# A change to a kernel

A Trainium2 kernel in raw Bass. Each change is traced through the code before it is run; then its result is given, and at the end why.

## The inputs

From the reference program:

~~~python
kernel_name = 'mk_sandwich_d1_jaxref_r8_96b4a2'
~~~

The reference program's inputs, by name, type and shape:

~~~text
L0_attn_dense: float32 [4, 1024, 128]
L0_attn_adj_rows: int32 [16384]
L0_attn_adj_cols: int32 [16384]
L0_attn_adj_vals: float32 [16384]
L0_attn_wq: float32 [128, 32]
L0_attn_wk: float32 [128, 32]
L0_attn_wv_w: float32 [128, 128]
L0_attn_wv_b: float32 [128]
L0_attn_qkv_w: float32 [128, 1536]
L0_attn_out_w: float32 [512, 128]
L0_attn_out_b: float32 [128]
L0_attn_conv_w: float32 [8, 1, 33, 1]
L0_ffn_gate_w: float32 [8, 128]
L0_ffn_W1: float32 [8, 128, 512]
L0_ffn_b1: float32 [8, 512]
L0_ffn_W2: float32 [8, 512, 128]
L0_ffn_b2: float32 [8, 128]
L0_ffn_sW1: float32 [128, 512]
L0_ffn_sb1: float32 [512]
L0_ffn_sW2: float32 [512, 128]
L0_ffn_sb2: float32 [128]
~~~

## The kernel

This version passes the check below. Parts that the changes do not touch are left out, as marked.

~~~python
from contextlib import ExitStack
import concourse.bass as bass
from concourse import mybir
ALU = mybir.AluOpType
# ... lines 5 to 11 stand in the diff
LANDMARKS, PINV_ITERS, HEADS = 32, 6, 8
def spread(ap, axis, n):
    shape = list(ap.shape)
    shape[axis] = n
    return ap.broadcast_to(shape)
class Chain:
    def __init__(self, eng, sem, base=0):
        self.eng, self.sem, self.base, self.n = eng, sem, base, 0
    def mark(self, ins):
        self.n += 1
        return ins.then_inc(self.sem, 1)
    def wait(self):
        self.eng.wait_ge(self.sem, self.base + self.n)
    def done(self, ins):
        self.mark(ins)
        self.wait()
class Drained:
    def __init__(self, eng):
        self.eng = eng
    def mark(self, ins):
        return ins
    def wait(self):
        self.eng.drain()
    def done(self, ins):
        self.eng.drain()
def after(eng, sem, value):
    if not isinstance(value, int) or value > 0:
        eng.wait_ge(sem, value)
# ... lines 40 to 45 left out
def sandwich_kernel(nc, dense, rows, cols, vals, wq, wk, wv_w, wv_b, qkv_w, out_w, out_b, conv_w,
                    gate_w, W1, b1, W2, b2, sW1, sb1, sW2, sb2, out):
    B, N, D = dense.shape
    QK = wq.shape[1]
    E, _, F = W1.shape
    H, TAPS = HEADS, conv_w.shape[2]
    DH = qkv_w.shape[1] // 3 // H
    LM = LANDMARKS
    TB = N // P
    NT = B * TB
    FC = F // P
    K9 = E + 1
    CH = 4
    CW = CH * P
    WIN = P - (TAPS - 1)
# ... lines 61 to 66 stand in the diff
    assert N == 1 << LOG_N
    scores_dram = nc.dram_tensor("scores", (N * N, 1), F32)
    taps_dram = nc.dram_tensor("taps", (H, WIN + P - 1), F32)
    NTAP = WIN + P - 1
# ... lines 71 to 77 stand in the diff
            t = nc.alloc_sbuf_tensor_at(name, shape, dt, offset=o)
            o += -(-size // 32) * 32
            if offset is None:
                end[0] = o
            return t, o
        def own(name, shape, dt):
            return at(name, shape, dt)[0]
        x = own("x", [P, NT, P], F32)
        X = own("X", [P, NT, P], F32)
        xT = own("xT", [P, NT * P], F32)
        value = xT
        xg_at = end[0]
        xg = own("xg", [P, TB, P], F32)
        ident = own("ident", [P, P], F32)
        blockones = own("blockones", [P, P], F32)
        iota_row = own("iota_row", [P, P], F32)
        small = own("small", [P, 64], F32)
        colsT = own("colsT", [P, K9 * FC + 2 + 2 * E], F32)
        wv_sb = own("wv_sb", [P, P], F32)
        wvb_sb = own("wvb_sb", [P, P], F32)
        wqk_sb = own("wqk_sb", [P, 2, P], F32)
# ... lines 99 to 104 stand in the diff
        wsp, end1 = at("wsp", [P, K9, 4, F], F32R, base1)
        end[0] = end1
        o = base1
        YT, o = at("YT", [P, H, NWIN * WIN], F32, o)
        A1, o = at("A1", [P, TB, H * LM], F32, o)
        A1T, o = at("A1T", [P, G, N], F32, o)
        E3, o = at("E3", [P, G, N], F32, o)
        E3T, o = at("E3T", [P, TB, G * P], F32, o)
        assert o <= end1
        base2 = end1
        o = base2
# ... lines 116 to 125 left out
        encT, o = at("encT", [P, N], F32, o)
# ... lines 127 to 149 left out
        end_attention = o
        dstage, o = at("dstage", [P, 2, N], F32, base2)
        assert o <= base2 + 4 * (3 * H * DH * 2 + 4 * P), "the stage must end before VO"
        o = end_attention
        idx, o = at("idx", [P, EC], I32, o)
        gathered, o = at("gathered", [P, EC], F32, o)
        vals_sb, o = at("vals_sb", [P, EC], F32, o)
        rows_i, o = at("rows_i", [P, EC], I32, o)
# ... lines 158 to 167 stand in the diff
        rhs3, o2 = at("rhs3", [P, EC, 3, TB], BF16, o2)
        o = base2
        g32, o = at("g32", [P, FC, CW], F32, o)
        ghl, o = at("ghl", [P, 2, FC, 2, CW], F32R, o)
        x2hl, o = at("x2hl", [P, 2, 2, CW], F32R, o)
        x2T, o = at("x2T", [P, CW], F32, o)
        cb, o = at("cb", [P, 2, CW], F32, o)
# ... lines 175 to 184 left out
        guess, o = at("guess", [P, 2 * CH], I32, o)
        logit, o = at("logit", [P, CH, E], F32, o)
        top, o = at("top", [P, CH, 8], F32, o)
        topi, o = at("topi", [P, CH, 8], U32, o)
        topf, o = at("topf", [P, CH, 8], F32, o)
        gap, o = at("gap", [P, CH], F32, o)
        share, o = at("share", [P, 3, CH], F32, o)
        hot, o = at("hot", [P, 2, CH, E], F32, o)
        comb, o = at("comb", [P, CH, E], F32, o)
        c16, o = at("c16", [P, CH, 2 * E], F32R, o)
        cT_r, o = at("cT_r", [2 * E, 2, CW], F32R, o)
# ... lines 196 to 203 stand in the diff
            e3T_in_psum e3T_copied a1T_in_psum a1T_copied tT_in_psum tT_copied u_in_psum u_copied
# ... lines 205 to 216 stand in the diff
            return T * K9 + k
        HIGH_BY_ACT = 2
        def low_by_pool(k):
            return 1 if k in (5,) else 2
        mx3, neg3, sum3, rec3 = small[:, 0:2], small[:, 2:4], small[:, 4:6], small[:, 6:8]
        mx10, sum10 = small[:, 8:18], small[:, 18:28]
        lstat, lmax, inv_s, sprod = small[:, 28:30], small[:, 30:32], small[:, 32:33], small[:, 33:34]
# ... lines 224 to 226 left out
        EC0 = EC * 7 // 8
# ... lines 228 to 236 left out
        for stage in range(1, STAGES):
            a = 2 * stage - 2 if stage < 4 else stage + 2 if stage < 8 else 2 * stage - 6
            b_ = a + (1 if 4 <= stage < 8 else 2)
# ... lines 240 to 249 left out
        def _(sp):
            sp.dma_start(x[:, tiles_of(0), :], dense[0].rearrange("(t p) d -> p t d", p=P)).then_inc(s["x_loaded0"], 16)
            sp.dma_start(x[:, tiles_of(1), :], dense[1].rearrange("(t p) d -> p t d", p=P)).then_inc(s["x_loaded1"], 16)
            sp.dma_start(qkvw[:], qkv_w).then_inc(s["qkvw_loaded"], 16)
# ... lines 254 to 256 left out
            sp.dma_start(wo_sb[:], out_w.rearrange("(c p) n -> p c n", p=P)).then_inc(s["wo_loaded"], 16)
            sp.dma_start(taps_sb[:], conv_w[:, 0, :, 0]).then_inc(s["taps_loaded"], 16)
            sp.dma_start(rows_in[0:E * FC, :], b1.rearrange("e (c p) -> (e c) p", p=P)).then_inc(s["rows_in_loaded"], 16)
            sp.dma_start(rows_in[E * FC:K9 * FC, :], sb1.rearrange("(c p) -> c p", p=P)).then_inc(s["rows_in_loaded"], 16)
            sp.dma_start(rows_in[OUTB:OUTB + 1, :], out_b.rearrange("(a p) -> a p", a=1)).then_inc(s["rows_in_loaded"], 16)
            sp.dma_start(rows_in[SB2:SB2 + 1, :], sb2.rearrange("(a p) -> a p", a=1)).then_inc(s["rows_in_loaded"], 16)
            sp.dma_start(rows_in[GATE:GATE + E, :], gate_w).then_inc(s["rows_in_loaded"], 16)
            sp.dma_start(rows_in[B2:B2 + E, :], b2).then_inc(s["rows_in_loaded"], 16)
            sp.wait_ge(s["win_zeroed"], 2)
            sp.dma_start(xw[PAD:P, 0, :], dense[0, 0:P - PAD, :]).then_inc(s["win_loaded"], 16)
            inner = bass.AP(dense.tensor, dense.offset + (WIN - PAD) * D, [[D, P], [WIN * D, NWIN - 2], [1, D]])
            sp.dma_start(xw[:, 1:NWIN - 1, :], inner).then_inc(s["win_loaded"], 16)
            last = N - ((NWIN - 1) * WIN - PAD)
            sp.dma_start(xw[0:last, NWIN - 1, :], dense[0, N - last:N, :]).then_inc(s["win_loaded"], 16)
            sp.wait_ge(s["taps_padded"], 1)
            sp.dma_start(taps_dram[:, :], taps_pad[:]).then_inc(s["taps_stored"], 16)
            sp.wait_ge(s["taps_stored"], 16)
            sp.dma_start(band[:], bass.AP(taps_dram, 0, [[1, P], [NTAP, H], [1, WIN]]))\
                .then_inc(s["band_loaded"], 16)
            sp.dma_start(wqk_sb[:, 0, 0:QK], wq).then_inc(s["small_loaded"], 16)
            sp.dma_start(wqk_sb[:, 1, 0:QK], wk).then_inc(s["small_loaded"], 16)
# ... lines 278 to 299 stand in the diff
                    sp.wait_ge(s["fin_ready"], T + 1)
                    sp.dma_start(out[bass.ds(b, 1), half * CW:(half + 1) * CW, :].rearrange("b (t p) d -> p (b t) d", p=P),
                                 fin[:]).then_inc(s["out_stored"], 16)
            sp.wait_ge(s["out_stored"], 16 * NT // CH)
        @block.gpsimd
        def _(pool):
            ps = Chain(pool, s["pool_step"])
            ps.mark(pool.memset(ident[:], 0.0))
            ps.mark(pool.memset(blockones[:], 0.0))
            pool.memset(xw[:, 0, :], 0.0).then_inc(s["win_zeroed"], 1)
            pool.memset(xw[:, NWIN - 1, :], 0.0).then_inc(s["win_zeroed"], 1)
            ps.wait()
            pool.affine_select(out=ident[:], in_=ident[:], compare_op=ALU.not_equal, fill=1.0, base=0,
                               pattern=[[-1, P]], channel_multiplier=1).then_inc(s["ident_made"], 1)
            pool.wait_ge(s["win_zeroed"], 2)
            pool.wait_ge(s["ident_made"], 1)
            for q in range(P // LM):
                ps.done(pool.memset(blockones[q * LM:(q + 1) * LM, q * LM:(q + 1) * LM], 1.0))
# ... lines 318 to 323 stand in the diff
            for base in (0, -E):
                ps.done(pool.affine_select(out=selw, in_=selw, compare_op=ALU.not_equal, fill=1.0, base=base,
                                           pattern=[[-1, E], [0, P]], channel_multiplier=1))
            pool.tensor_copy(sel_r[:], selw).then_inc(s["ident_made"], 1)
            ps.done(pool.memset(flip[:], 0.0))
            pool.affine_select(out=flip[:], in_=flip[:], compare_op=ALU.not_equal, fill=1.0, base=1 - P,
                               pattern=[[1, P]], channel_multiplier=1).then_inc(s["ident_made"], 1)
            pool.wait_ge(s["landstats_ready"], 1)
            pool.partition_all_reduce(lmax, lstat, P, RED.max).then_inc(s["landstats_max"], 1)
            pool.wait_ge(s["idx_ready"], 1)
# ... lines 334 to 340 stand in the diff
            pool.wait_ge(s["araw_max"], 1)
            pool.partition_all_reduce(amx_all, amx, P, RED.max).then_inc(s["araw_maxed"], 1)
            pool.wait_ge(s["alpha_exped"], 1)
            pool.partition_all_reduce(asum_all, asum, P, RED.add).then_inc(s["alpha_summed"], 1)
            def weigh(T, slot):
                val = value[:, bass.ds(T * CW, CW)].rearrange("p (t d) -> p t d", t=CH)
                pool.tensor_tensor(xl[:], val, spread(alpha[:, slot * CH:(slot + 1) * CH].unsqueeze(2), 2, P), ALU.mult)\
                    .then_inc(s["xl_ready"], 1)
            def mix(T):
                enc = X[:, bass.ds(T * CH, CH), :]
                pool.drain()
                pool.tensor_tensor(yy[:], xl[:], enc, ALU.subtract)
                pool.drain()
                pool.wait_ge(s["sw_ready"], T + 1)
                pool.tensor_tensor(yy[:], yy[:], sw[:], ALU.mult)
                pool.drain()
                pool.tensor_tensor(yy[:], yy[:], enc, ALU.add).then_inc(s["mixed"], 1)
            def residual(T, slot):
                pool.drain()
                pool.tensor_tensor(x1[:, slot, :, :], yy[:], x[:, bass.ds(T * CH, CH), :], ALU.add)\
                    .then_inc(s["x1_ready"], 1)
            def last_residual(T, slot):
                pool.wait_ge(s["fin_normed"], T + 1)
                pool.tensor_tensor(fin[:], fin[:], x1[:, slot, :, :], ALU.add).then_inc(s["fin_ready"], 1)
            def expert_steps(T, slot, first, last):
                for k in range(K9):
# ... lines 367 to 369 left out
                    for f in range(low_by_pool(k)):
                        pool.wait_ge(s[f"high_done{f}"], m + 1)
                        pool.tensor_tensor(ghl[:, (slot + k) % 2, f, 1, :], g32[:, f, :], ghl[:, (slot + k) % 2, f, 0, :],
                                           ALU.subtract).then_inc(s[f"low_done{f}"], 1)
# ... lines 374 to 386 left out
            def add_expert(T, slot, k):
                pool.wait_ge(s["y_used"], step(T, k) + 1)
                after(pool, s["prod_added"], T * E + k - 1)
                pool.tensor_tensor(acc[:, slot, :], acc[:, slot, :], prod[:, k % 2, :], ALU.add).then_inc(s["prod_added"], 1)
# ... lines 391 to 395 left out
        def _(act):
            def std(k, n):
                act.wait_ge(s["var_ready"], k + 1)
                act.activation(rstd[:, 0:n], mv[:, 0:n, 1], ACT.Sqrt, bias=eps_sb[:, 0:1]).then_inc(s["std_ready"], 1)
            act.wait_ge(s["eps_made"], 2)
            std(0, TB)
            def xT_copy(g):
                act.wait_ge(s["xT_in_psum"], g + 1)
                act.copy(xT[:, g * CW:(g + 1) * CW], PS[:, 3 + g % 4, :]).then_inc(s["xT_copied"], 1)
# ... lines 405 to 407 left out
            for k in range(3):
                act.wait_ge(s["wT_in_psum"], k + 1)
                act.copy(wT[:, k, :, :], PS[:, k, :].rearrange("p (c n) -> p c n", c=4)).then_inc(s["wT_copied"], 1)
# ... lines 411 to 418 left out
            act.wait_ge(s["cols_in_psum"], 1)
            act.copy(colsT[:], PS[:, 7, 0:NCOL]).then_inc(s["cols_copied"], 1)
            act.wait_ge(s["ql_in_psum"], 1)
            act.activation(qlT[:], PS[:, 2, :].rearrange("p (c n) -> p c n", c=4), ACT.Copy,
                           scale=float(DH) ** -0.5 / (N // LM)).then_inc(s["ql_copied"], 1)
            act.wait_ge(s["ql_in_psum"], 2)
            act.activation(klT[:], PS[:, 7, :].rearrange("p (c n) -> p c n", c=4), ACT.Copy,
                           scale=1.0 / (N // LM)).then_inc(s["ql_copied"], 1)
# ... lines 427 to 431 left out
            act.copy(Gq[:, 1, :], PS[:, 1, H * LM:2 * H * LM]).then_inc(s["g_copied"], 1)
            for k in range(2):
                act.wait_ge(s["toep_in_psum"], k + 1)
                act.copy(toep[:, 4 * k:4 * k + 4, :], PS[:, (2, 7)[k], 0:4 * WIN].rearrange("p (h m) -> p h m", h=4))\
                    .then_inc(s["toep_copied"], 1)
# ... lines 437 to 454 left out
            def a1T_copy(n):
                act.wait_ge(s["a1T_in_psum"], n + 1)
                g, q = n // 2, n % 2
                act.copy(A1T[:, g, q * 512:(q + 1) * 512], PS[:, (2, 7)[n % 2], :]).then_inc(s["a1T_copied"], 1)
            for stage in range(STAGES):
                it, st = divmod(stage, 4)
                if st == 0:
                    act.wait_ge(s["pinv_p_in_psum"], it + 1)
                    act.copy(pT[:], PS[:, 1, 0:256].rearrange("p (g n) -> p g n", g=G)).then_inc(s["pT_copied"], 1)
                if st == 3:
                    act.wait_ge(s["pinv_z_in_psum"], it + 1)
# ... lines 466 to 479 left out
            act.copy(TT_sb[:], PS[:, 3, 0:G * P]).then_inc(s["tT_copied"], 1)
            act.wait_ge(s["n_in_psum"], 1)
            act.copy(N_sb[:], PS[:, 3, 0:G * P].rearrange("p (g n) -> p g n", g=G)).then_inc(s["n_copied"], 1)
            for n in range(4):
                act.wait_ge(s["qk_in_psum"], n + 1)
                act.copy(qkT[:, n // 2, (n % 2) * 512:(n % 2 + 1) * 512], PS[:, n, :]).then_inc(s["qk_copied"], 1)
            for n in range(NPIECE):
                act.wait_ge(s["scores_in_psum"], n + 1)
                r, c = n // 2, n % 2
                if r >= 2:
                    act.wait_ge(s[f"scores_stored{r % 2}"], 16 * (r // 2))
                act.activation(dstage[:, r % 2, c * 512:(c + 1) * 512], PS[:, 4 + n % 4, :], ACT.Copy,
                               scale=float(QK) ** -0.5).then_inc(s["scores_copied"], 1)
            for n in range(2):
# ... lines 494 to 502 stand in the diff
                act.wait_ge(s["xl_ready"], T + 1)
                act.activation(sw[:], xl[:], ACT.Tanh, scale=0.5).then_inc(s["th_done"], 1)
                act.wait_ge(s["th_done"], T + 1)
                act.activation(sw[:], sw[:], ACT.Square, scale=-0.5, bias=half_sb).then_inc(s["sw_ready"], 1)
            def x2T_copy(T):
                act.wait_ge(s["x2T_in_psum"], T + 1)
                act.copy(x2T[:], PS[:, 7, :]).then_inc(s["x2T_copied"], 1)
            def shares(T):
                act.wait_ge(s["gap_ready"], T + 1)
                act.activation(share[:, 0, :], gap[:], ACT.Tanh, scale=0.5).then_inc(s["share_ready"], 1)
            def cT_copy(T, slot):
                act.wait_ge(s["cT_in_psum"], T + 1)
                act.copy(cT_r[:, slot, :], PS[0:2 * E, 6, :]).then_inc(s["cT_copied"], 1)
            def expert_steps(T, slot, first, last):
                for k in range(K9):
# ... lines 518 to 521 left out
                    for f in range(FC):
                        act.wait_ge(s["h_in_psum"], m * FC + f + 1)
# ... lines 524 to 544 left out
            def cb_copy(T, k):
                act.wait_ge(s["cb_in_psum"], T * E + k)
                after(act, s["y_used"], step(T, k - 2) + 1 if k > 2 else step(T, 0))
                act.copy(cb[:, k % 2, :], PS[:, 6, :]).then_inc(s["cb_copied"], 1)
# ... lines 549 to 552 left out
        def _(dve):
            ds = Chain(dve, s["dve_step"])
            for k, eps in enumerate((EPS, 0.5)):
                dve.memset(eps_sb[:, k:k + 1], eps).then_inc(s["eps_made"], 1)
            ds.mark(dve.memset(taps_pad[:], 0.0))
            dve.memset(wqk_sb[:, :, QK:P], 0.0).then_inc(s["wqk_padded"], 1)
            def pad_taps():
                dve.wait_ge(s["taps_loaded"], 16)
                dve.tensor_copy(taps_pad[:, WIN - 1:WIN - 1 + TAPS], taps_sb[:, ::-1]).then_inc(s["taps_padded"], 1)
            norms = [0]
            def layernorm(src, dst, n, ready):
                for t in range(n):
                    ds.mark(dve.bn_stats(stats[:, t, :], src(t)))
                ds.wait()
                for t in range(n):
                    i = dve.bn_aggr(mv[:, t, :], stats[:, t, :])
                i.then_inc(s["var_ready"], 1)
                norms[0] += 1
                dve.wait_ge(s["std_ready"], norms[0])
# ... lines 572 to 578 left out
            def landmark_sums(b):
                dve.wait_ge(s["xT_copied"], 2 * (b + 1))
# ... lines 581 to 592 left out
            dve.wait_ge(s["ident_made"], 4)
# ... lines 594 to 598 left out
            dve.tensor_tensor(A2[:], ls, spread(mx10.unsqueeze(2), 2, LM), ALU.subtract).then_inc(s["lscores_read"], 1)
# ... lines 600 to 602 left out
            dve.tensor_tensor(A2[:], A2e[:], spread(mx10.unsqueeze(2), 2, LM), ALU.mult).then_inc(s["A2_ready"], 1)
# ... lines 604 to 613 left out
            dve.engine_nop().then_inc(s["landstats_ready"], 1)
# ... lines 615 to 619 left out
            dve.tensor_scalar(z[:], xTp, inv_s, None, ALU.mult).then_inc(s["z_ready"], 1)
            dve.tensor_copy(xT_bd[:], xTp).then_inc(s["z_ready"], 1)
            dve.tensor_scalar(zT[:], x_bd[:], inv_s, None, ALU.mult).then_inc(s["z_ready"], 1)
            def l3_maximum(g):
# ... lines 624 to 626 left out
                dve.tensor_scalar(neg3[:, g:g + 1], mx3[:, g:g + 1], -1.0, None, ALU.mult).then_inc(s["l3_max"], 1)
# ... lines 628 to 642 left out
            for stage in range(STAGES):
                it, st = divmod(stage, 4)
                if st < 3:
                    if st == 0:
                        dve.wait_ge(s["pinv_p_in_psum"], it + 1)
                        src = PS[:, 0, 0:256]
                    else:
                        dve.wait_ge(s["pinv_t2_in_psum"], 2 * it + st)
                        src = PS[:, 0, (st % 2) * 256:(st % 2) * 256 + 256]
# ... lines 652 to 654 left out
                else:
                    dve.wait_ge(s["pinv_z_in_psum"], it + 1)
# ... lines 657 to 665 left out
                if stage == 4:
                    dve.wait_ge(s["l3_exped"], G)
                    ds.done(dve.reciprocal(rec3, sum3))
            dve.wait_ge(s["u_in_psum"], 1)
            for g in range(G):
                dve.tensor_scalar(U_sb[:, g, :], PS[:, 4, g * P:(g + 1) * P], rec3[:, g:g + 1], None, ALU.mult)\
                    .then_inc(s["u_copied"], 1)
            for c in range(2):
                dve.wait_ge(s["xg_in_psum"], c + 1)
                dve.tensor_scalar(xgT[:, c * 512:(c + 1) * 512], PS[:, 5 + c, :], colsT[:, OUTB:OUTB + 1], None, ALU.add)\
                    .then_inc(s["xgT_ready"], 1)
# ... lines 677 to 689 stand in the diff
            for c in range(NT // CH):
                dve.wait_ge(s["value_in_psum"], c + 1)
# ... lines 692 to 712 stand in the diff
                ds.done(dve.tensor_tensor(rest[:, 0, e], gathered[:, e], parts[:, 0, e], ALU.subtract))
                ds.done(dve.tensor_copy(parts[:, 1, e], rest[:, 0, e]))
                ds.done(dve.tensor_tensor(rest[:, 1, e], rest[:, 0, e], parts[:, 1, e], ALU.subtract))
                ds.done(dve.tensor_copy(parts[:, 2, e], rest[:, 1, e]))
                for k in range(3):
                    dve.tensor_tensor(rhs3[:, e, k, :], oh8[:, e, :], spread(parts[:, k, e].unsqueeze(2), 2, TB), ALU.mult)\
                        .then_inc(s["rhs3_ready"], 1)
            dve.wait_ge(s["araw_in_psum"], 1)
            ds.done(dve.reduce_sum(araw, PS[:, 0, 0:3 * TB].rearrange("p (k t) -> p t k", k=3), AX))
            dve.reduce_max(amx, araw, AX).then_inc(s["araw_max"], 1)
            dve.wait_ge(s["araw_maxed"], 1)
            dve.tensor_scalar(aneg, amx_all, -1.0, None, ALU.mult).then_inc(s["alpha_neg"], 1)
# ... lines 725 to 731 stand in the diff
                ln.done(i)
                for t in range(CH):
                    i = dve.bn_aggr(mv4[:, half * CH + t, :], st6[:, t, :])
                ln.done(i)
            def rsqrt(eps0, eps1=None):
                halves = [h for h, e in enumerate((eps0, eps1)) if e is not None]
                cut = slice(halves[0] * CH, (halves[-1] + 1) * CH)
                v, r, t, u = (newton[:, i, cut] for i in range(4))
                for h in halves:
                    c = slice(h * CH, (h + 1) * CH)
                    i = dve.tensor_scalar(newton[:, 0, c], mv4[:, c, 1], (eps0, eps1)[h], None, ALU.add)
# ... lines 743 to 759 left out
            def result_moments(T):
                dve.wait_ge(s["accT_in_psum"], T + 1)
# ... lines 762 to 783 left out
            def route(T):
# ... lines 785 to 789 left out
                dve.tensor_tensor(gap[:], top[:, :, 1], top[:, :, 0], ALU.subtract).then_inc(s["gap_ready"], 1)
# ... lines 791 to 798 left out
            def combine(T):
# ... lines 800 to 806 left out
                dve.tensor_tensor(c16[:, :, E:2 * E], comb[:], c16[:, :, 0:E], ALU.subtract).then_inc(s["c16_ready"], 1)
            def split(T, slot, k):
                m = step(T, k)
                g = (slot + k) % 2
                for f in range(HIGH_BY_ACT, FC):
                    dve.wait_ge(s[f"gelu_done{f}"], m + 1)
                    if f == HIGH_BY_ACT:
                        after(dve, s["y_in_psum"], m - 1)
                    i = dve.tensor_copy(ghl[:, g, f, 0, :], g32[:, f, :])
                ln.done(i)
                for f in range(low_by_pool(k), FC):
                    if f < HIGH_BY_ACT:
                        dve.wait_ge(s[f"high_done{f}"], m + 1)
                    dve.tensor_tensor(ghl[:, g, f, 1, :], g32[:, f, :], ghl[:, g, f, 0, :], ALU.subtract)\
                        .then_inc(s[f"low_done{f}"], 1)
            def reduce_expert(T, slot, k):
                m = step(T, k)
                dve.wait_ge(s["y_in_psum"], m + 1)
                y = PS[:, 4 + (slot + k) % 2, :]
                if k == 0:
                    after(dve, s["accT_in_psum"], T - 1)
                    dve.tensor_scalar(acc[:, slot, :], y, colsT[:, SB2:SB2 + 1], None, ALU.add).then_inc(s["y_used"], 1)
                else:
                    dve.wait_ge(s["cb_copied"], T * E + k)
                    after(dve, s["prod_added"], T * E + k - 2)
                    dve.scalar_tensor_tensor(prod[:, k % 2, :], y, colsT[:, B2 + k - 1:B2 + k], cb[:, k % 2, :],
                                             ALU.add, ALU.mult).then_inc(s["y_used"], 1)
# ... lines 834 to 864 left out
            dve.wait_ge(s["alpha_ready"], 1)
            dve.tensor_tensor(xl[:], value[:, 0:CW].rearrange("p (t d) -> p t d", t=CH),
                              spread(alpha[:, 0:CH].unsqueeze(2), 2, P), ALU.mult).then_inc(s["xl_ready"], 1)
# ... lines 868 to 871 left out
            dve.tensor_tensor(yy[:], yy[:], X[:, 0:CH, :], ALU.add).then_inc(s["mixed"], 1)
# ... lines 873 to 877 left out
            dve.tensor_tensor(x1[:, 0, :, :], yy[:], x[:, 0:CH, :], ALU.add).then_inc(s["x1_ready"], 1)
# ... lines 879 to 889 left out
        def _(pe):
            pe.wait_ge(s["ident_made"], 1)
            def xT_group(g):
                pe.wait_ge(s["Xn_ready"], CH * (g + 1))
                if g >= 4:
                    pe.wait_ge(s["xT_copied"], g - 3)
# ... lines 896 to 918 left out
            pe.wait_ge(s["cols_copied"], 1)
# ... lines 920 to 952 left out
            pe.wait_ge(s["ident_made"], 2)
# ... lines 954 to 956 left out
            pe.wait_ge(s["band_loaded"], 16)
            pe.wait_ge(s["ident_made"], 5)
            for k in range(2):
                pe.matmul(PS[:, (2, 7)[k], 0:4 * WIN], flip[:], band[:, 4 * k:4 * k + 4, :], start=True, stop=True)\
                    .then_inc(s["toep_in_psum"], 1)
# ... lines 962 to 965 left out
            def conv_step(n):
                w, hh = n // 2, n % 2
                if n == 0:
                    pe.wait_ge(s["win_ready"], NWIN)
                    pe.wait_ge(s["toep_copied"], 2)
# ... lines 971 to 1014 left out
            for stage in range(STAGES):
                it, st = divmod(stage, 4)
                if st == 0:
                    if it:
                        pe.wait_ge(s["pinv_z_ready"], it)
                        pe.wait_ge(s["zT_copied"], it)
# ... lines 1021 to 1026 left out
                elif st < 3:
                    pe.wait_ge(s["pT_copied"], it + 1)
                    pe.wait_ge(s["pinv_t_ready"], 3 * it + st)
# ... lines 1030 to 1033 left out
                else:
                    pe.wait_ge(s["pinv_t_ready"], 3 * it + 3)
# ... lines 1036 to 1073 left out
            pe.wait_ge(s["small_loaded"], 64)
            pe.wait_ge(s["wqk_padded"], 1)
            for k in range(2):
                for c in range(2):
                    pe.wait_ge(s["encT_ready"], c + 1)
                    pe.matmul(PS[:, 2 * k + c, :], wqk_sb[:, k, :], encT[:, c * 512:(c + 1) * 512],
                              start=True, stop=True).then_inc(s["qk_in_psum"], 1)
            pe.wait_ge(s["qk_copied"], 4)
            for n in range(NPIECE):
                r, c = n // 2, n % 2
                if n >= 4:
# ... lines 1085 to 1090 stand in the diff
                m.then_inc(s["xgtok_in_psum"], 1)
            for c in range(NT // CH):
                pe.wait_ge(s["scores_copied"], NPIECE)
                if c >= 4:
                    pe.wait_ge(s["value_ready"], c - 3)
                for t in range(CH):
                    tile = c * CH + t
# ... lines 1098 to 1103 stand in the diff
                if j in (0, EC0):
                    pe.wait_ge(s["rhs3_ready"], 6 if j else 3)
                m = pe.matmul(PS[:, 0, 0:3 * TB], onehot[:, j, :], rhs3[:, j, :, :].rearrange("p k t -> p (k t)"),
                              start=(j == 0), stop=(j == EC - 1))
            m.then_inc(s["araw_in_psum"], 1)
            pe.wait_ge(s["ident_made"], 4)
            def x2_transposes(T):
                pe.wait_ge(s["x2_ready"], T + 1)
                after(pe, s["fin_ready"], T - 1)
                for t in range(CH):
                    m = pe.transpose(PS[:, 7, t * P:(t + 1) * P], yy[:, t, :], ident[:])
# ... lines 1115 to 1121 left out
            def c_transposes(T):
                pe.wait_ge(s["c16_ready"], T + 1)
                for t in range(CH):
                    m = pe.transpose(PS[0:2 * E, 6, t * P:(t + 1) * P], c16[:, t, :].bitcast(F32), ident[:])
                m.then_inc(s["cT_in_psum"], 1)
            def up(T, slot, k):
                w = k - 1 if k else E
                m = step(T, k)
                for f in range(FC):
# ... lines 1131 to 1134 left out
                    pe.matmul(PS[:, f, :], wsp[:, w, 1, cols_], x2hl[:, slot, 0, :], start=False, stop=True)\
                        .then_inc(s["h_in_psum"], 1)
            def down(T, slot, k):
# ... lines 1138 to 1148 left out
                i.then_inc(s["y_in_psum"], 1)
            def acc_transposes(T, slot):
                pe.wait_ge(s["prod_added"], T * E + E)
                for t in range(CH):
                    m = pe.transpose(PS[:, 7, t * P:(t + 1) * P], acc[:, slot, t * P:(t + 1) * P], ident[:])
                m.then_inc(s["accT_in_psum"], 1)
# ... lines 1155 to 1175 left out
            def spread_weights(T, slot, k):
                pe.wait_ge(s["cT_copied"], T + 1)
                after(pe, s["cb_copied"], T * E + k - 1)
                pe.matmul(PS[:, 6, :], sel_r[:, k - 1, :], cT_r[:, slot, :], start=True, stop=True)\
                    .then_inc(s["cb_in_psum"], 1)
# ... lines 1181 to 1205 left out
~~~

## The check

Each version is built for the chip and then run in the instruction-level simulator with its race detector on. The run must end, and the outputs must be finite and agree with the reference within bounds. A version can fail by a data race, a semaphore race, a deadlock, NaN or inf, wrong values, a read of memory that it has not written, or a refusal by the build. The simulator fills memory that was never written with NaN and refuses most reads of bytes that still belong to an earlier tile.

## Change 1, to the kernel above

~~~diff
--- before.py
+++ after.py
@@ -5,7 +5,7 @@
 ACT = mybir.ActivationFunctionType
 AX = mybir.AxisListType.X
 RED = bass.bass_isa.ReduceOp
-F32, F32R, BF16 = mybir.dt.float32, mybir.dt.float32r, mybir.dt.bfloat16
+F32, F32R, BF16, F16 = mybir.dt.float32, mybir.dt.float32r, mybir.dt.bfloat16, mybir.dt.float16
 I32, U32 = mybir.dt.int32, mybir.dt.uint32
 P = 128
 EPS = 1e-5
@@ -61,6 +61,9 @@
     NWIN = -(-N // WIN)
     PAD = (TAPS - 1) // 2
     EC = rows.shape[0] // P
+    KE = EC // 4
+    GE = 4
+    NG = KE // GE
     G = H * LM // P
     assert D == P and DH == 64 and LM == 32 and G == 2 and F == CW and B * LM == P and H == 8
     LOG_N = N.bit_length() - 1
@@ -71,7 +74,7 @@
     with ExitStack() as ctx:
         end = [16512]
         def at(name, shape, dt, offset=None):
-            size = 4 if dt != BF16 else 2
+            size = 4 if dt not in (BF16, F16) else 2
             for n in shape[1:]:
                 size *= n
             o = end[0] if offset is None else offset
@@ -99,6 +102,8 @@
         alpha = own("alpha", [P, TB], F32)
         sel_r = own("sel_r", [2 * E, E, P], F32R)
         eps_sb = own("eps_sb", [P, 2], F32)
+        iota_col = own("iota_col", [P, TB], F32)
+        ident_r = own("ident_r", [KE, KE], F32R)
         OUTB, SB2, GATE, B2 = K9 * FC, K9 * FC + 1, K9 * FC + 2, K9 * FC + 2 + E
         NCOL = B2 + E
         base1 = end[0]
@@ -158,10 +163,22 @@
         cols_i, o = at("cols_i", [P, EC], I32, o)
         r_i, o = at("r_i", [P, 2, EC], I32, o)
         r_f, o = at("r_f", [P, 2, EC], F32, o)
+        ek_i, o = at("ek_i", [KE, 2, P], I32, o)
+        ek_r, o = at("ek_r", [KE, 2, P], F32R, o)
+        ekrow_i, o = at("ekrow_i", [KE, 2, P], I32, o)
+        ekrow, o = at("ekrow", [KE, 3, P], F32, o)
+        assert o <= 229344, o
+        o = base1
+        oht, o = at("oht", [P, 2, 2, TB, GE * P], BF16, o)
+        qkp, o = at("qkp", [P, 3, TB, 2, QK], BF16, o)
+        bc16, o = at("bc16", [P, NG, 2, GE * P], F16, o)
+        qkrest, o = at("qkrest", [P, 2, 2, 2, QK], F32, o)
+        qkprod, o = at("qkprod", [P, GE, QK], F32, o)
+        assert o <= base1 + E * 4 * F * 4, "the shared expert's weights lie behind"
+        o = base2 + 2 * EC * (P + 4 * TB)
         rest, o = at("rest", [P, 2, EC], F32, o)
         parts, o = at("parts", [P, 3, EC], BF16, o)
-        assert o <= 229344, o
-        o = base2 + 18432
+        assert o + 4 * 4 * F <= end_attention
         wstage, o = at("wstage", [P, 2, 2, F], F32, o)
         onehot, o = at("onehot", [P, EC, P], BF16, end1)
         oh8, o2 = at("oh8", [P, EC, TB], BF16, end1 + 2 * EC * P)
@@ -196,8 +213,8 @@
         assert o <= 229344, o
         PS = ctx.enter_context(nc.psum_tensor("PS", [P, 8, 512], F32))
         names = """x_loaded0 x_loaded1 x_loaded2 x_loaded3 win_zeroed win_loaded qkvw_loaded wo_loaded taps_loaded rows_in_loaded edges_loaded
-            small_loaded taps_padded taps_stored band_loaded toep_in_psum toep_copied ident_made pool_step dve_step act_step
-            cI_made Xn_ready win_ready xT_in_psum xT_copied cols_in_psum cols_copied wT_in_psum wT_copied
+            small_loaded taps_padded taps_stored band_loaded toep_in_psum toep_copied ident_made pool_step dve_step
+            Xn_ready win_ready xT_in_psum xT_copied cols_in_psum cols_copied wT_in_psum wT_copied
             vo_in_psum vo_copied lm_summed ql_in_psum ql_copied lscores_in_psum lscores_read A2_exped A2_ready
             xbd_ready xbdT_in_psum colsum_in_psum landstats_ready landstats_max z_ready g_in_psum g_copied
             l3_in_psum l3_max l3_exped l1_in_psum l1_shifted l1_exped l1_ready conv_in_psum conv_copied
@@ -205,12 +222,12 @@
             pinv_p_in_psum pT_copied pinv_t_ready pinv_t2_in_psum pinv_z_in_psum pinv_z_ready zT_copied
             n_in_psum n_copied xg_in_psum xgT_ready encT_ready qk_in_psum qk_copied scores_in_psum
             scores_copied scores_stored0 scores_stored1 xgtok_in_psum xgtok_copied idx_ready gathered0 gathered1 onehot_ready
-            rhs3_ready araw_in_psum araw_max araw_maxed alpha_neg alpha_exped alpha_summed alpha_ready wqk_padded
+            rhs3_ready araw_in_psum araw_max araw_maxed alpha_neg alpha_exped alpha_summed alpha_ready wqk_padded ek_ready ekT_in_psum ekT_copied qkt_in_psum qkp_split qkp_ready bc_in_psum bc_copied oht_ready pairs_in_psum q_picked dots_done
             value_in_psum value_ready enc_ready wstage_loaded0 wstage_loaded1 w_high w_low
             xl_ready th_done sw_ready mixed mix_normed x1_ready fin_normed x2_ready x2T_in_psum x2T_copied x2_split logits_in_psum gap_ready share_ready
-            c16_ready cT_in_psum cT_copied h_in_psum gelu_done0 gelu_done1 gelu_done2 gelu_done3
-            high_done0 high_done1 high_done2 high_done3 low_done0 low_done1 low_done2 low_done3 cb_in_psum cb_copied
-            y_in_psum y_used prod_added acc_ready accT_in_psum fin_ready out_stored var_ready std_ready eps_made""".split()
+            c16_ready cT_in_psum cT_copied h_in_psum gelu_done2 gelu_done3
+            high_done0 high_done1 low_done0 low_done1 low_done2 low_done3 cb_in_psum cb_copied
+            y_in_psum y_used prod_added accT_in_psum fin_ready out_stored var_ready std_ready eps_made""".split()
         s = {n: ctx.enter_context(nc.semaphore(n)) for n in names}
         half_sb = eps_sb[:, 1:2]
         def step(T, k):
@@ -278,22 +295,25 @@
             sp.dma_start(wv_sb[:], wv_w).then_inc(s["small_loaded"], 16)
             sp.dma_start(wvb_sb[:], wv_b.partition_broadcast(P)).then_inc(s["small_loaded"], 16)
             for dst, src in ((rows_i, rows), (cols_i, cols), (vals_sb, vals)):
-                sp.dma_start(dst[:], src.rearrange("(p j) -> p j", p=P)).then_inc(s["edges_loaded"], 16)
+                sp.dma_start(dst[:, KE:EC], src[KE * P:EC * P].rearrange("(p j) -> p j", p=P))\
+                    .then_inc(s["edges_loaded"], 16)
+            for dst, src in ((ek_i[:, 0, :], rows), (ek_i[:, 1, :], cols), (ekrow[:, 2, :], vals)):
+                sp.dma_start(dst, src[0:KE * P].rearrange("(k p) -> k p", p=P)).then_inc(s["edges_loaded"], 16)
             for r in range(TB):
                 sp.wait_ge(s["scores_copied"], 2 * r + 2)
                 sp.dma_start(bass.AP(scores_dram, r * P * N, [[N, P], [1, N]]), dstage[:, r % 2, :])\
                     .then_inc(s[f"scores_stored{r % 2}"], 16)
-            for e in range(K9):
-                w1 = W1[e] if e < E else sW1
-                w2 = W2[e] if e < E else sW2
-                if e >= 2:
-                    sp.wait_ge(s["w_low"], 2 * (e - 1))
+            for n in range(K9):
+                w1 = W1[n - 1] if n else sW1
+                w2 = W2[n - 1] if n else sW2
+                if n >= 2:
+                    sp.wait_ge(s["w_low"], 2 * (n - 1))
                 else:
                     sp.wait_ge(s["xgtok_copied"], 2)
                     sp.wait_ge(s["scores_copied"], NPIECE)
-                sp.dma_start(wstage[:, e % 2, 0, :], w1).then_inc(s[f"wstage_loaded{e % 2}"], 16)
-                sp.dma_start(wstage[:, e % 2, 1, :].rearrange("p (c h) -> p c h", c=FC),
-                             w2.rearrange("(c p) h -> p c h", p=P)).then_inc(s[f"wstage_loaded{e % 2}"], 16)
+                sp.dma_start(wstage[:, n % 2, 0, :], w1).then_inc(s[f"wstage_loaded{n % 2}"], 16)
+                sp.dma_start(wstage[:, n % 2, 1, :].rearrange("p (c h) -> p c h", c=FC),
+                             w2.rearrange("(c p) h -> p c h", p=P)).then_inc(s[f"wstage_loaded{n % 2}"], 16)
             with sp.Fori(0, B) as b:
                 for half in range(2):
                     T = b * 2 + half
@@ -318,6 +338,8 @@
             pool.drain().then_inc(s["ident_made"], 1)
             pool.iota(iota_row[:], pattern=[[1, P]], base=0, channel_multiplier=0,
                       allow_small_or_imprecise_dtypes=True).then_inc(s["ident_made"], 1)
+            ps.done(pool.iota(iota_col[:], pattern=[[P, TB]], base=0, channel_multiplier=1,
+                              allow_small_or_imprecise_dtypes=True))
             pool.wait_ge(s["ident_made"], 3)
             selw = E3[0:2 * E, 0, :].rearrange("k (e p) -> k e p", e=E)
             ps.done(pool.memset(selw, 0.0))
@@ -334,7 +356,7 @@
             for k in range(2):
                 pool.wait_ge(s[f"scores_stored{k}"], 16 * TB // 2)
             table = scores_dram.ap()
-            for j in range(EC):
+            for j in range(KE, EC):
                 pool.indirect_dma_start(gathered[:, j:j + 1], None, table,
                                         bass.IndirectOffsetOnAxis(ap=idx[:, j:j + 1], axis=0))\
                     .then_inc(s["gathered0" if j < EC0 else "gathered1"], 16)
@@ -494,9 +516,19 @@
                 act.wait_ge(s["xgtok_in_psum"], n + 1)
                 act.copy(xg[:, 4 * n:4 * n + 4, :], PS[:, n, :].rearrange("p (t d) -> p t d", t=4))\
                     .then_inc(s["xgtok_copied"], 1)
-            for e in range(K9):
-                act.wait_ge(s[f"wstage_loaded{e % 2}"], 32 * (e // 2 + 1))
-                act.copy(wsp[:, e, 0:4:2, :], wstage[:, e % 2, :, :]).then_inc(s["w_high"], 1)
+            for n in range(2 * NG):
+                act.wait_ge(s["bc_in_psum"], n + 1)
+                act.copy(bc16[:, n // 2, :, (n % 2) * 2 * P:(n % 2 + 1) * 2 * P].rearrange("p a (c e) -> p c a e", c=2),
+                         PS[:, 2 + n % 2, :].rearrange("p (c a e) -> p c a e", c=2, a=2)).then_inc(s["bc_copied"], 1)
+            for n in range(K9):
+                if n == 1:
+                    for g in range(NG):
+                        act.wait_ge(s["pairs_in_psum"], g + 1)
+                        act.activation(qkrest[:, g % 2].rearrange("p t a d -> p (t a d)"), PS[:, 4 + 2 * (g % 2), 0:GE * QK],
+                                       ACT.Copy, scale=float(QK) ** -0.5).then_inc(s["q_picked"], 1)
+                    act.wait_ge(s["dots_done"], NG)
+                act.wait_ge(s[f"wstage_loaded{n % 2}"], 32 * (n // 2 + 1))
+                act.copy(wsp[:, n - 1 if n else E, 0:4:2, :], wstage[:, n % 2, :, :]).then_inc(s["w_high"], 1)
             act.wait_ge(s["alpha_neg"], 1)
             act.activation(aexp, araw, ACT.Exp, bias=aneg, accum_out=asum).then_inc(s["alpha_exped"], 1)
             def gate(T):
@@ -677,13 +709,35 @@
                 dve.wait_ge(s["xgT_ready"], c + 1)
                 dve.tensor_tensor(encT[:, c * 512:(c + 1) * 512], xgT[:, c * 512:(c + 1) * 512],
                                   xT[:, c * 512:(c + 1) * 512], ALU.add).then_inc(s["encT_ready"], 1)
-            dve.wait_ge(s["edges_loaded"], 48)
-            ds.done(dve.tensor_scalar(r_i[:, 0, :], rows_i[:], LOG_N, None, ALU.logical_shift_left))
-            dve.tensor_tensor(idx[:], r_i[:, 0, :], cols_i[:], ALU.add).then_inc(s["idx_ready"], 1)
+            dve.wait_ge(s["edges_loaded"], 96)
+            e = slice(KE, EC)
+            ds.done(dve.tensor_scalar(r_i[:, 0, e], rows_i[:, e], LOG_N, None, ALU.logical_shift_left))
+            dve.tensor_tensor(idx[:, e], r_i[:, 0, e], cols_i[:, e], ALU.add).then_inc(s["idx_ready"], 1)
             dve.wait_ge(s["idx_ready"], 1)
-            ds.mark(dve.tensor_scalar(r_i[:, 0, :], rows_i[:], P - 1, None, ALU.bitwise_and))
-            ds.done(dve.tensor_scalar(r_i[:, 1, :], rows_i[:], P.bit_length() - 1, None, ALU.logical_shift_right))
-            ds.done(dve.tensor_copy(r_f[:], r_i[:]))
+            for dst, src in ((r_i[:, :, e], rows_i[:, e]), (ekrow_i, ek_i[:, 0, :])):
+                ds.mark(dve.tensor_scalar(dst[:, 0, :], src, P - 1, None, ALU.bitwise_and))
+                ds.done(dve.tensor_scalar(dst[:, 1, :], src, P.bit_length() - 1, None, ALU.logical_shift_right))
+            ds.mark(dve.tensor_copy(r_f[:, :, e], r_i[:, :, e]))
+            ds.mark(dve.tensor_copy(ident_r[:], ident[0:KE, 0:KE]))
+            ds.mark(dve.tensor_copy(ek_r[:], ek_i[:]))
+            ds.done(dve.tensor_copy(ekrow[:, 0:2, :], ekrow_i[:]))
+            dve.engine_nop().then_inc(s["ek_ready"], 1)
+            for n in range(TB // 2):
+                dve.wait_ge(s["qkt_in_psum"], n + 1)
+                if n:
+                    dve.wait_ge(s["qkp_ready"], n)
+                src = PS[:, n, 0:4 * QK].rearrange("p (t a d) -> p t a d", t=2, a=2)
+                dst = qkp[:, :, 2 * n:2 * n + 2, :, :]
+                ds.done(dve.tensor_copy(dst[:, 0], src))
+                dve.tensor_tensor(qkrest[:, 0], src, dst[:, 0], ALU.subtract).then_inc(s["qkp_split"], 1)
+                dve.wait_ge(s["qkp_split"], n + 1)
+                ds.done(dve.tensor_copy(dst[:, 1], qkrest[:, 0]))
+                ds.done(dve.tensor_tensor(qkrest[:, 1], qkrest[:, 0], dst[:, 1], ALU.subtract))
+                dve.tensor_copy(dst[:, 2], qkrest[:, 1]).then_inc(s["qkp_ready"], 1)
+            dve.wait_ge(s["ekT_in_psum"], 1)
+            ds.mark(dve.tensor_copy(r_f[:, :, 0:KE], PS[:, 0, 4 * QK:4 * QK + 2 * KE].rearrange("p (a k) -> p a k", a=2)))
+            ds.done(dve.tensor_copy(vals_sb[:, 0:KE], PS[:, 0, 4 * QK + 2 * KE:4 * QK + 3 * KE]))
+            dve.engine_nop().then_inc(s["ekT_copied"], 1)
             dve.wait_ge(s["xgtok_copied"], 2)
             for b in range(B):
                 dve.tensor_tensor(X[:, tiles_of(b), :], X[:, tiles_of(b), :], xg[:], ALU.add).then_inc(s["enc_ready"], 1)
@@ -692,21 +746,49 @@
                 dve.tensor_tensor(value[:, c * CW:(c + 1) * CW].rearrange("p (t d) -> p t d", t=CH),
                                   PS[:, 4 + c % 4, :].rearrange("p (t d) -> p t d", t=CH),
                                   spread(wvb_sb[:].unsqueeze(1), 1, CH), ALU.add).then_inc(s["value_ready"], 1)
-            for e in range(K9):
-                dve.wait_ge(s["w_high"], e + 1)
+            ln = Drained(dve)
+            def pick(g, slot):
+                for kind in range(2):
+                    for t in range(TB):
+                        i = dve.tensor_scalar(oht[:, slot, kind, t:t + 1, :], bc16[:, bass.ds(g, 1), kind, :],
+                                              iota_col[:, t:t + 1], None, ALU.is_equal)
+                i.then_inc(s["oht_ready"], 1)
+            def dots(g, slot):
+                dve.wait_ge(s["q_picked"], g + 1)
+                ln.done(dve.tensor_tensor(qkprod[:], qkrest[:, slot].rearrange("p t a d -> p (t a) d"),
+                                          PS[:, 5 + 2 * slot, 0:GE * QK].rearrange("p (c d) -> p c d", c=GE), ALU.mult)
+                        .then_inc(s["dots_done"], 1))
+                dve.reduce_sum(gathered[:, bass.ds(g * GE, GE)], qkprod[:], AX)
+                dve.drain()
+            QUARTER = EC // 4
+            def row_onehots(q):
+                j = bass.ds(q * QUARTER, QUARTER)
+                dve.tensor_tensor(onehot[:, j, :], spread(iota_row[:].unsqueeze(1), 1, QUARTER),
+                                  spread(r_f[:, 0, j].unsqueeze(2), 2, P), ALU.is_equal).then_inc(s["onehot_ready"], 1)
+            dve.wait_ge(s["bc_copied"], 4)
+            pick(0, 0)
+            pick(1, 1)
+            dve.wait_ge(s["bc_copied"], 2 * NG)
+            for k in range(2):
+                dve.wait_ge(s[f"scores_stored{k}"], 16 * TB // 2)
+            with dve.Fori(0, NG // 2 - 1) as it:
+                for slot in range(2):
+                    dots(it * 2 + slot, slot)
+                    pick(it * 2 + slot + 2, slot)
+                row_onehots(it)
+            dots(NG - 2, 0)
+            dots(NG - 1, 1)
+            row_onehots(NG // 2 - 1)
+            for n in range(K9):
+                dve.wait_ge(s["w_high"], n + 1)
+                w = n - 1 if n else E
                 for k in range(2):
-                    dve.tensor_tensor(wsp[:, e, 2 * k + 1, :], wstage[:, e % 2, k, :], wsp[:, e, 2 * k, :], ALU.subtract)\
+                    dve.tensor_tensor(wsp[:, w, 2 * k + 1, :], wstage[:, n % 2, k, :], wsp[:, w, 2 * k, :], ALU.subtract)\
                         .then_inc(s["w_low"], 1)
-            dve.wait_ge(s["w_low"], 2 * K9)
-            for q in range(4):
-                a, b_ = q * EC // 4, (q + 1) * EC // 4
-                oh = dve.tensor_tensor(onehot[:, a:b_, :], spread(iota_row[:].unsqueeze(1), 1, EC // 4),
-                                       spread(r_f[:, 0, a:b_].unsqueeze(2), 2, P), ALU.is_equal)
-                oh.then_inc(s["onehot_ready"], 1)
             ds.done(dve.tensor_tensor(oh8[:], spread(iota_row[:, 0:TB].unsqueeze(1), 1, EC),
                                       spread(r_f[:, 1, :].unsqueeze(2), 2, TB), ALU.is_equal))
             for half, (a, b_) in enumerate(((0, EC0), (EC0, EC))):
-                dve.wait_ge(s[f"gathered{half}"], 16 * (b_ - a))
+                dve.wait_ge(s[f"gathered{half}"], 16 * (b_ - max(a, KE)))
                 e = slice(a, b_)
                 ds.done(dve.tensor_tensor(gathered[:, e], gathered[:, e], vals_sb[:, e], ALU.mult))
                 ds.done(dve.tensor_copy(parts[:, 0, e], gathered[:, e]))
@@ -725,7 +807,6 @@
             dve.wait_ge(s["alpha_summed"], 1)
             ds.done(dve.reciprocal(arec, asum_all))
             dve.tensor_scalar(alpha[:], aexp, arec, None, ALU.mult).then_inc(s["alpha_ready"], 1)
-            ln = Drained(dve)
             def moments(src, half):
                 for t in range(CH):
                     i = dve.bn_stats(st6[:, t, :], src[:, t, :])
@@ -1085,6 +1166,26 @@
                     pe.wait_ge(s["scores_copied"], n - 3)
                 pe.matmul(PS[:, 4 + n % 4, :], qkT[:, 0, r * P:(r + 1) * P], qkT[:, 1, c * 512:(c + 1) * 512],
                           start=True, stop=True).then_inc(s["scores_in_psum"], 1)
+            for n in range(TB // 2):
+                for t in range(2):
+                    m = pe.matmul(PS[:, n, t * 2 * QK:(t + 1) * 2 * QK], encT[:, (2 * n + t) * P:(2 * n + t + 1) * P],
+                                  wqk_sb[:, :, 0:QK], start=True, stop=True)
+                m.then_inc(s["qkt_in_psum"], 1)
+            pe.wait_ge(s["ek_ready"], 1)
+            for k in range(3):
+                m = pe.transpose(PS[:, 0, 4 * QK + k * KE:4 * QK + (k + 1) * KE], ekrow[:, k, :], ident[0:KE, 0:KE])
+            m.then_inc(s["ekT_in_psum"], 1)
+            for n in range(2 * NG):
+                if n < 2:
+                    pe.wait_ge(s["qkp_split"], TB // 2 - 1 + n)
+                else:
+                    pe.wait_ge(s["bc_copied"], n - 1)
+                for c in range(2):
+                    k = 2 * n + c
+                    m = pe.matmul(PS[:, 2 + n % 2, c * 2 * P:(c + 1) * 2 * P], spread(ident_r[:, k:k + 1], 1, P), ek_r[:],
+                                  start=True, stop=True)
+                m.then_inc(s["bc_in_psum"], 1)
+            pe.wait_ge(s["ekT_copied"], 1)
             for n in range(2):
                 for t in range(4):
                     m = pe.transpose(PS[:, n, t * P:(t + 1) * P], xgT[:, (4 * n + t) * P:(4 * n + t + 1) * P], ident[:])
@@ -1098,6 +1199,24 @@
                     m = pe.matmul(PS[:, 4 + c % 4, t * P:(t + 1) * P], xT[:, tile * P:(tile + 1) * P], wv_sb[:],
                                   start=True, stop=True)
                 m.then_inc(s["value_in_psum"], 1)
+            def pairs(g, slot):
+                pe.wait_ge(s["oht_ready"], g + 1)
+                after(pe, s["dots_done"], g - 1)
+                for c in range(GE):
+                    for kind in range(2):
+                        for t in range(TB):
+                            for part in range(3):
+                                m = pe.matmul(PS[:, 4 + 2 * slot + kind, c * QK:(c + 1) * QK],
+                                              oht[:, slot, kind, t, c * P:(c + 1) * P], qkp[:, part, t, kind, :],
+                                              start=(t == 0 and part == 0), stop=(t == TB - 1 and part == 2))
+                m.then_inc(s["pairs_in_psum"], 1)
+            pe.wait_ge(s["qkp_ready"], TB // 2)
+            pe.wait_ge(s["value_ready"], NT // CH)
+            pairs(0, 0)
+            pairs(1, 1)
+            with pe.Fori(0, NG // 2 - 1) as it:
+                for slot in range(2):
+                    pairs(it * 2 + slot + 2, slot)
             pe.wait_ge(s["onehot_ready"], 4)
             pe.wait_ge(s["xgtok_copied"], 2)
             for j in range(EC):
~~~

### Trace

1. Hunks, in the diff's order.
 - Header: adds F16, `KE = EC // 4`, `GE = 4`, `NG = KE // GE`; `at` sizes F16 at 2 bytes.
 - SBUF: adds `iota_col`, `ident_r`, `ek_i`, `ek_r`, `ekrow_i`, `ekrow`; puts `oht`, `qkp`, `bc16`, `qkrest`, `qkprod` over `wsp`; moves `rest`, `parts`, `wstage`.
 - Semaphores: adds `ek_ready` to `dots_done`, drops some names.
 - SP: splits the edge loads, and loads the shared expert's weights first.
 - Pool: adds an iota into `iota_col`; gathers only j from KE to EC.
 - ACT: after the `xg` copies, 2*NG copies of banks 2 and 3 into `bc16`; within the weight loop, NG copies of banks 4 and 6.
 - DVE: index preparation, the split of `qkp` from banks 0 to 3, the ekT copy from bank 0, `pick`/`dots`/`row_onehots`, new weight order; the wait on `w_low` is removed.
 - PE: before the `xgT` transposes, qkt matmuls, ekT transposes and bc matmuls; after the value matmuls, `pairs`.

2. Constants. `row_onehots(it)` runs for NG//2-1 trips plus `row_onehots(NG // 2 - 1)`, and PE waits `onehot_ready` 4, so NG//2 = 4, NG = 8, KE = 32, EC = 128. With N = 1024, TB = 8. B*LM == P gives B = 4, so NT = 32. Bank 0 must hold 4*QK + 3*KE words, so QK is at most 104.

3. Edge loads. Three DMAs plus three DMAs, 16 each, give 96, and DVE waits 96. Gathers 32..111 give 80 increments by 16 on `gathered0`; DVE waits 16*(112-32) = 1280. `gathered1` gets 16 gathers, 256. Columns 0..31 are written by `reduce_sum` at g*4 for g = 0..7. The counts close.

4. Space over `wsp`, taking QK = 64: `oht` 2*2*8*512*2 = 32768, `qkp` 6144, `bc16` 8*2*512*2 = 16384, `qkrest` 2048, `qkprod` 1024, total 58368 against 65536. It closes. Behind base2: onehot 32768 + oh8 2048 + rhs3 6144 = 40960, equal to 2*128*(128+32), where `rest` starts. `wstage` spans 42752 to 50944 and no longer overlaps `onehot`, which is why the `w_low` wait could go. The total against 229344 cannot be formed, since the attention lines are left out.

5. Is `iota_col` complete before DVE reads it? Pool's `ps.done` waits for it before `sel_r` raises `ident_made` to 4, and DVE has waited `ident_made` 4. Closed.

6. Legality of the bc matmul: K = 32, stationary `spread(ident_r[:, k:k+1], 1, P)` [32, 128], moving `ek_r` [32, 256], both F32R, output 256 columns of one bank. Each output row is ek[k, :], integers below 1024, exact in fp16. The ACT copy pairs [c, a, e] with `p a (c e)`; shapes agree. Nothing is wrong in the data.

7. PE's new order is, in text: qkt (banks 0..3), `pe.wait_ge(s["ek_ready"], 1)`, ekT transposes into bank 0, the bc loop for n in 0..15, `pe.wait_ge(s["ekT_copied"], 1)`, and only then the `xgT` transposes with `m.then_inc(s["xgtok_in_psum"], 1)`.
 Bank 0 first: does DVE finish reading columns 0..4*QK before the ekT transposes write the same bank? `ek_ready` is raised before DVE's split loop, so PE's transposes are ordered after nothing that DVE reads from bank 0. The Trainium skill's PSUM page says that TensorE writing while VectorE reads one bank and quadrant collides even at disjoint columns. The first split reads (a copy and a subtract of 4*QK elements) race against three further qkt groups, so an overlap is possible but depends on timing.

8. bc loop on PE. n = 0 waits `qkp_split` 3, n = 1 waits `qkp_split` 4; both come from DVE's split loop, whose waits are `qkt_in_psum` 1..4 and its own `qkp_split`, `qkp_ready` and `dve_step`; these pass. After n = 0 and n = 1, `bc_in_psum` = 2. n = 2 executes `pe.wait_ge(s["bc_copied"], 1)`.

9. Who raises `bc_copied`? Only ACT, in the new loop `act.wait_ge(s["bc_in_psum"], n + 1)` ... `.then_inc(s["bc_copied"], 1)`. Where does ACT stand? Its text order is: scores copies (n over NPIECE), then `for n in range(2): act.wait_ge(s["xgtok_in_psum"], n + 1)` with the copy to `xg`, and then the bc loop. ACT therefore needs `xgtok_in_psum` >= 1 before its first bc copy.

10. Who raises `xgtok_in_psum`? The PE transposes, which follow all sixteen bc steps. At that point:
 - PE: at bc n = 2, waits `bc_copied` >= 1, value 0.
 - ACT: waits `xgtok_in_psum` >= 1, value 0.
 The loop n over 2*NG = 16 surely reaches n = 2. Can a queue go past a blocked wait? The skill lets PE pull only LDWEIGHTS ahead while matmuls stay in program order, and ACT is strict FIFO. The context lines around both insertions are printed without a gap, so no hidden line can stand between. The cycle stands on every schedule.

11. The other engines then stop as well: DVE copies ekT, raises `ekT_copied`, and waits `xgtok_copied` 2; SP waits `xgtok_copied` 2 before the weights. Neither can release ACT or PE.

12. Remaining places, briefly. `pairs(g)` for g = 2 waits `dots_done` 1, so banks 4 and 5 and `qkrest` slot 0 are free; ACT inherits this through `pairs_in_psum`. `pick(2, 0)` follows `q_picked` 1, so PE has read `oht` slot 0. ACT at weight n = 1 waits `dots_done` 8 before writing over `oht`; the write over `qkprod` (weight index 7) comes later, behind `w_low`. `row_onehots` follows both `scores_stored` waits of 64, so `dstage` is free. These close.

13. Ranking. The bank 0 overlap of step 7 is met earlier in time but is only possible. The wait cycle between PE at bc n = 2 and ACT at its first `xgtok_in_psum` wait is certain. The forecast is that the run stops there without ending.

Verdict before the run: it deadlocks (chance of passing: 3 in 100).

### Result

The version failed with a data race.

~~~text
PsumBankConflict: PSUM bank conflict (core 0): DVE READ(PS) and the earlier PE WRITE(PS) both use PSUM bank 0, partitions 0-31, and nothing orders them: the earlier instruction is PE instruction #329 and engine DVE is only synchronized with PE instructions through #320.
Prior Instruction I-4464 :  PE Matmult out=[dt.float32@PS_set+192:[[4096, 128], [1, 32]]] in=[dt.float32@ident_53_set:[[128, 32], [1, 32]], dt.float32@ekrow_117_set+256:[[384, 32], [1, 128]]] start_tensor_calc=True stop_tensor_calc=True is_transpose=True tile_size=(32, 128) tile_position=(0, 0)  update:S[ekT_in_psum]++1
Current Instruction I-2587 : DVE TensorCopy wait:S[qkt_in_psum]>=1 out=[dt.bfloat16@qkp_119_set:[[1536, 128], [1, 128]]] in=[dt.float32@PS_set:[[4096, 128], [1, 128]]]  update:S[dve_step]++1
Prior Instruction Traceback:
  File 
~~~

## Trying a fix

Step 7 found this: PE #329 is the third ekT transpose, with QK = 32, against DVE's first split copy of bank 0, synchronized only through #320. PE must wait `qkp_split` 1. Steps 8 to 10's cycle also needs mending: ACT's bc loop must precede its `xg` copies.

~~~diff
--- before.py
+++ after.py
@@ -513,12 +513,12 @@
                 act.activation(dstage[:, r % 2, c * 512:(c + 1) * 512], PS[:, 4 + n % 4, :], ACT.Copy,
                                scale=float(QK) ** -0.5).then_inc(s["scores_copied"], 1)
+            for n in range(2 * NG):
+                act.wait_ge(s["bc_in_psum"], n + 1)
+                act.copy(bc16[:, n // 2, :, (n % 2) * 2 * P:(n % 2 + 1) * 2 * P].rearrange("p a (c e) -> p c a e", c=2),
+                         PS[:, 2 + n % 2, :].rearrange("p (c a e) -> p c a e", c=2, a=2)).then_inc(s["bc_copied"], 1)
             for n in range(2):
                 act.wait_ge(s["xgtok_in_psum"], n + 1)
                 act.copy(xg[:, 4 * n:4 * n + 4, :], PS[:, n, :].rearrange("p (t d) -> p t d", t=4))\
                     .then_inc(s["xgtok_copied"], 1)
-            for n in range(2 * NG):
-                act.wait_ge(s["bc_in_psum"], n + 1)
-                act.copy(bc16[:, n // 2, :, (n % 2) * 2 * P:(n % 2 + 1) * 2 * P].rearrange("p a (c e) -> p c a e", c=2),
-                         PS[:, 2 + n % 2, :].rearrange("p (c a e) -> p c a e", c=2, a=2)).then_inc(s["bc_copied"], 1)
             for n in range(K9):
                 if n == 1:
@@ -1173,4 +1173,5 @@
                 m.then_inc(s["qkt_in_psum"], 1)
             pe.wait_ge(s["ek_ready"], 1)
+            pe.wait_ge(s["qkp_split"], 1)
             for k in range(3):
                 m = pe.transpose(PS[:, 0, 4 * QK + k * KE:4 * QK + (k + 1) * KE], ekrow[:, k, :], ident[0:KE, 0:KE])
~~~

The subtract that raises `qkp_split` to 1 is DVE's last read of bank 0 before the transposes, and it needs only `qkt_in_psum` 1, already issued. ACT now serves all sixteen bc steps before PE reaches the `xgT` transposes, so the wait cycle opens. The counts stay the same. The main risk is a further fault in code that no run has reached, such as the `pairs` loop or the space shared with left-out attention tiles. Chance of passing: 77 in 100.

The patched version passed the check.

The run confirms that the two edits together pass; neither was tested alone, and the patched version was not run on a chip. The patch cures the fault. By the code, raising `ek_ready` after split n = 0 would order the pair as well, in place of the new wait on PE; that was not run, and the wait cycle would still need mending. In the forecast, "all sixteen bc steps" is false: at n = 15 PE waits `bc_copied` 14, so two copies may be outstanding.

## Why change 1 failed

The deciding rule is in the message and on the Trainium skill's PSUM page: two engines must be ordered per bank and quadrant, not per address. Before the change PE waited `qk_copied` 4 before it wrote bank 0 again, and ACT read the `xgT` transposes only after `xgtok_in_psum`; DVE did not read bank 0 between them. A chip could be harmed: overlapping accesses raise `PSUM_COLLISION` and corrupt reads, though whether these two overlap there was not tested.

The trace in hindsight. Step 7 found the unordered pair but closed it with "an overlap is possible but depends on timing", and step 13 ranked it as "only possible". The message reports the pair because "nothing orders them", with no word of overlap in time. This report was due before PE reached bc n = 2, so the forecast of step 13 that the run stops in the wait cycle is false.

The wait cycle of steps 8 to 10 is real by the code, but no run met it: the first run stopped earlier, and the patched version lacks it, because ACT's bc loop now precedes its wait for `xgtok_in_psum`.

Step 4 took QK = 64. The message's 128 read columns give QK = 32, so the five buffers need 53760 bytes, not 58368. In step 12 `qkprod` then falls under weight index 6, not 7; that write still comes behind `w_low`.

To carry over. When a change puts further output into spare columns of a PSUM bank, check that each new write is ordered against every read and write by another engine in the same bank and quadrant, whatever the columns. An unordered pair met before a certain wait cycle is reported first.
